# A change to a kernel

A Trainium2 kernel in Tile for eight cores. Each change is traced through the code before it is run; then its result is given, and at the end why.

## The inputs

From the reference program:

~~~python
kernel_name = 'mk_vit_tower_cls_d1_tok_img512_r4_51b2c3'
~~~

The reference program's inputs, by name, type and shape, before any split over the cores:

~~~text
x: bfloat16 [64, 3, 96, 96]
cls_tok: bfloat16 [1, 1, 128]
L0_tok_w: bfloat16 [128, 768]
L0_tok_b: bfloat16 [128]
L0_attn_Wq: bfloat16 [128, 128]
L0_attn_Wk: bfloat16 [128, 128]
L0_attn_Wv: bfloat16 [128, 128]
L0_attn_Wb: bfloat16 [8, 128]
L0_attn_mixing: bfloat16 [8, 128]
L0_attn_Wd: bfloat16 [128, 128]
L0_attn_bd: bfloat16 [128]
L0_ffn_g1: bfloat16 [128, 8]
L0_ffn_g2: bfloat16 [8, 128, 8]
L0_ffn_W1: bfloat16 [8, 8, 128, 256]
L0_ffn_b1: bfloat16 [8, 8, 256]
L0_ffn_W2: bfloat16 [8, 8, 256, 128]
L0_ffn_b2: bfloat16 [8, 8, 128]
~~~

## The kernel

This version passes the check below.

~~~python
import numpy as np
import concourse.bass as bass
import concourse.tile as tile
import ml_dtypes
from concourse import mybir
from concourse.dve_ops import TENSOR_MUL_SAT
from concourse.kernels.custom_comms.mesh import tile_mesh_allgather_device
BF = mybir.dt.bfloat16
F32 = mybir.dt.float32
F16 = mybir.dt.float16
I32 = mybir.dt.int32
ENG = mybir.EngineType
ALU = mybir.AluOpType
ACTF = mybir.ActivationFunctionType
X = mybir.AxisListType.X
L = 37
NB = 8
T = NB * L
TP = 100
NT = 3
NTOK = TP * NT
BIG = 3.0e38
LAG = 2
AHEAD = 3
SB = 16.0
def input_shard_spec():
    return {"x": (("core_a", "core_b", "hbm"), None, None, None)}
def kernel(tc: tile.TileContext, ins: dict, outs: list) -> None:
    nc = tc.nc
    out = outs[0]
    x = ins["x"]
    consts = np.zeros((128, 128), np.float32)
    consts[:, :128] = np.eye(128)
    ind = np.zeros((2, NTOK), np.float32)
    for t in range(T):
        ind[1 if t % L == 0 else 0, t] = 1.0
    consts_d = nc.inline_tensor(consts.astype(ml_dtypes.bfloat16), name="consts_tab")
    uc = np.ones((128, 3 * TP), np.float32)
    uc[:TP, :TP] = np.triu(np.ones((TP, TP)), 1) - 1000.0 * np.eye(TP)
    io = np.zeros((128, 304), np.float32)
    io[:, 0:300] = np.arange(300)[None, :] - 1000.0
    for t in range(NT):
        io[:, 300 + t] = np.arange(128) + 128 * t - 1000.0
    uc_d = nc.inline_tensor(uc.astype(ml_dtypes.bfloat16), name="uc_tab")
    io_d = nc.inline_tensor(io.astype(np.float16), name="io_tab")
    ind_d = nc.inline_tensor(ind.astype(ml_dtypes.bfloat16), name="ind_tab")
    from contextlib import ExitStack
    with ExitStack() as es:
        wp = es.enter_context(tc.sbuf_pool(name="wp", bufs=1))
        front = ExitStack()
        dp = es.enter_context(tc.tile_pool(name="dp", bufs=1, space=bass.MemoryType.DRAM))
        ph = es.enter_context(tc.psum_pool(name="ph", bufs=1))
        vp = es.enter_context(tc.sbuf_pool(name="vp", bufs=1))
        sp = front.enter_context(tc.sbuf_pool(name="sp", bufs=1))
        pp = es.enter_context(tc.psum_pool(name="pp", bufs=1))
        def bank(shape, dtype, name):
            return pp.tile(shape, dtype, name=name, tag="w", bufs=6)
        xs = sp.tile([96, 3, 768], BF, name="xs")
        xv = x.rearrange("b c (k r) w -> c b k (r w)", r=8)
        tokw = sp.tile([128, 768], BF, name="tokw")
        wqk = sp.tile([128, 2, 128], BF, name="wqk")
        wvd_in = sp.tile([128, 2, 128], BF, name="wvd_in")
        nc.scalar.dma_start(out=tokw[:], in_=ins["L0_tok_w"][:, :])
        for c in range(3):
            eng = (nc.sync, nc.scalar, nc.sync)[c]
            for b0 in range(0, 8, 8):
                eng.dma_start(out=xs[:, c, :], in_=xv[c])
        idb = wp.tile([128, 128], BF, name="idb")
        nc.gpsimd.dma_start(out=idb[:], in_=consts_d[:, :])
        bw = sp.tile([64, 2, 256], BF, name="bw")
        nc.gpsimd.dma_start(out=bw[:, 0, :], in_=ins["L0_ffn_b1"].rearrange("g e h -> (g e) h"))
        nc.gpsimd.dma_start(out=bw[:, 1, :], in_=ins["L0_ffn_W1"].rearrange("g e d h -> (g e) d h")[:, 127, :])
        mw = sp.tile([16, 128], BF, name="mw")
        nc.gpsimd.dma_start(out=mw[0:8], in_=ins["L0_attn_mixing"][:, :])
        nc.gpsimd.dma_start(out=mw[8:16], in_=ins["L0_attn_Wb"][:, :])
        indt = sp.tile([2, NTOK], BF, name="indt")
        nc.gpsimd.dma_start(out=indt[:], in_=ind_d[:, :])
        bc2 = sp.tile([2, 128], BF, name="bc2")
        nc.gpsimd.dma_start(out=bc2[0:1], in_=ins["L0_tok_b"][None, :])
        nc.gpsimd.dma_start(out=bc2[1:2], in_=ins["cls_tok"][0])
        nc.sync.dma_start(out=wqk[:, 0, :], in_=ins["L0_attn_Wq"][:, :])
        nc.sync.dma_start(out=wqk[:, 1, :], in_=ins["L0_attn_Wk"][:, :])
        nc.scalar.dma_start(out=wvd_in[:, 0, :], in_=ins["L0_attn_Wv"][:, :])
        nc.scalar.dma_start(out=wvd_in[:, 1, :], in_=ins["L0_attn_Wd"][:, :])
        bd = sp.tile([1, 128], BF, name="bd")
        nc.sync.dma_start(out=bd[:], in_=ins["L0_attn_bd"][None, :])
        gt = sp.tile([128, 72], F32, name="gt")
        gtb = sp.tile([128, 72], BF, name="gtb")
        nc.sync.dma_start(out=gtb[:, 0:8], in_=ins["L0_ffn_g1"][:, :])
        nc.sync.dma_start(out=gtb[:, 8:72].rearrange("d (g e) -> d g e", g=8), in_=ins["L0_ffn_g2"].rearrange("g d e -> d g e"))
        b2n = wp.tile([64, 128], BF, name="b2n")
        nc.sync.dma_start(out=b2n[:], in_=ins["L0_ffn_b2"].rearrange("g e h -> (g e) h"))
        uct = wp.tile([128, 3 * TP], BF, name="uct")
        nc.sync.dma_start(out=uct[:], in_=uc_d[:, :])
        iot = wp.tile([128, 304], F16, name="iot")
        nc.sync.dma_start(out=iot[:], in_=io_d[:, :])
        w1s, w2s = [], []
        for g in range(8):
            w1s.append(wp.tile([128, 8, 256], BF, name=f"w1_{g}"))
            w2s.append(wp.tile([128, 8, 2, 128], BF, name=f"w2_{g}"))
        nc.scalar.preload_act_table_set("natural_log_exp_and_others")
        ones = sp.tile([1, 128], BF, name="ones")
        nc.vector.memset(ones[:], 1.0)
        epst = sp.tile([128, 1], F32, name="epst")
        nc.vector.memset(epst[:], 1e-5)
        pT = sp.tile([128, 6, 3 * 128], BF, name="pT")
        nc.vector.memset(pT[:, :, 0:T].rearrange("p k (b l) -> p k b l", l=L)[:, :, :, 0], 0.0)
        nc.vector.memset(pT[:, :, T:], 0.0)
        onesE = sp.tile([128, 2, 2, 16], BF, name="onesE")
        nc.vector.memset(onesE[:], 0.0)
        nc.vector.memset(onesE[:, 0, 0, :], 1.0)
        nc.vector.memset(onesE[:, 1, 1, :], 1.0)
        xnT = sp.tile([128, 7 * L + 64 + 1], BF, name="xnT")
        nc.vector.memset(xnT[:, NTOK:], 0.0)
        AT = sp.tile([128, NB * 8 * L + 32], BF, name="AT")
        nc.vector.memset(AT[:, NB * 8 * L:], 0.0)
        ctxT = sp.tile([128, NTOK], BF, name="ctxT")
        nc.vector.memset(ctxT[:, T:], 0.0)
        vm = sp.tile([128, 2, 4, 4, 2, 16], BF, name="vm")
        nc.vector.memset(vm[:], 0.0)
        mine = wp.tile([128, NT, 128], BF, name="mine")
        every = wp.tile([128, 8, NT * 128], BF, name="every")
        nc.vector.memset(mine[:], 0.0)
        for g in range(2):
            nc.gpsimd.memset(w1s[g][:, 0, 0:1], 0.0)
        vrow = sp.tile([64, 256], BF, name="vrow")
        vra = sp.tile([64, 256], F32, name="vra")
        nc.gpsimd.tensor_scalar(vra[:], bw[:, 0, :], 1.0 / SB, None, op0=ALU.mult)
        nc.gpsimd.tensor_tensor(vrow[:], vra[:], bw[:, 1, :], op=ALU.subtract)
        vd = dp.tile([64, 256], BF, name="vd")
        nc.gpsimd.dma_start(out=vd[:], in_=vrow[:])
        for g in range(2, 8):
            nc.gpsimd.tensor_copy(w1s[g][0:64, 0, 0:1], vrow[:, 0:1])
        for g in range(8):
            nc.gpsimd.tensor_copy(w2s[g][0:64, 0, 0, 0:1], vrow[:, 0:1])
        def ztile(shape, dtype, name, val=0.0):
            t = wp.tile(shape, dtype, name=name)
            flat = t[:].rearrange("p " + " ".join("abc"[:len(shape) - 1]) + " -> p (" + " ".join("abc"[:len(shape) - 1]) + ")") if len(shape) > 2 else t[:]
            nc.gpsimd.memset(flat.bitcast(F32) if dtype == BF else flat, val)
            return t
        selg = ztile([128, NT, 8], BF, "selg")
        cg = ztile([128, NT, 192], BF, "cg")
        xb = ztile([128, NT, 128], BF, "xb")
        posP = ztile([128, NT, 8], F32, "posP", 5000.0)
        vbs = {}
        def load1(g):
            nc.sync.dma_start(out=w1s[g][:], in_=ins["L0_ffn_W1"][g].rearrange("e d h -> d e h"))
        def loadv(g):
            vbs[g] = vp.tile([128, 8, 256], BF, name="vb", tag="vb", bufs=3)
            nc.sync.dma_start(out=vbs[g][:], in_=vd[g * 8:(g + 1) * 8, :].partition_broadcast(128))
            nc.gpsimd.tensor_tensor(w1s[g][:], w1s[g][:], vbs[g][:], op=ALU.add)
        def load2(g):
            nc.sync.dma_start(out=w2s[g][:], in_=ins["L0_ffn_W2"][g].rearrange("e (p j) d -> p e j d", j=2))
        load1(0)
        load1(1)
        loadv(0)
        loadv(1)
        XgT = ztile([128, 8, NTOK], BF, "XgT")
        cTs = ztile([128, 8, NTOK], BF, "cTs")
        load1(2)
        load2(0)
        loadv(2)
        Ysb = ztile([128, 8, 384], BF, "Ysb")
        for g in range(3, 8):
            load1(g)
            loadv(g)
            load2(g - 2)
        load2(6)
        load2(7)
        DTb = ztile([128, 3, NT, 328], BF, "DTb")
        idf = sp.tile([128, 128], F32, name="idf")
        nid = sp.tile([100, 100], BF, name="nid")
        nc.vector.tensor_copy(idf[:], idb[:])
        nc.vector.tensor_scalar(nid[:], idb[0:100, 0:100], -1.0, None, op0=ALU.mult)
        pw = bank([128, 6, 128], BF, "pw")
        for k in range(6):
            nc.tensor.transpose(pw[:, k, :], tokw[:, k * 128:(k + 1) * 128], idb[:])
        wT = sp.tile([128, 6, 128], BF, name="wT")
        nc.scalar.copy(wT[:], pw[:])
        xr = sp.tile([96, 3, 6, 8, 16], BF, name="xr")
        for c in range(3):
            nc.vector.tensor_copy(xr[:, c], xs[:, c].rearrange("p (i w j) -> p w i j", i=8, w=6))
            pt = bank([128, 6, 96], BF, f"pt{c}")
            for w in range(6):
                nc.tensor.transpose(pt[:, w, :], xr[:, c, w].rearrange("p i j -> p (i j)"), idb[0:96, 0:96])
            ptv = pt.rearrange("p w (b k s) -> p s b k w", b=8, s=2)
            for s in range(2):
                for bh in range(2):
                    bs = slice(bh * 4, bh * 4 + 4)
                    dst = pT[:, c * 2 + s, bh * 4 * L:(bh * 4 + 4) * L].rearrange("p (b l) -> p b l", l=L)[:, :, 1:37].rearrange("p b (k w) -> p b k w", w=6)
                    if s == 0:
                        nc.vector.tensor_copy(dst, ptv[:, s, bs])
                    else:
                        nc.scalar.copy(dst, ptv[:, s, bs])
        h_ps = ph.tile([128, NT, 128], F32, name="h_ps", tag="h", bufs=1)
        first = True
        for k in range(6):
            for j in range(NT):
                nc.tensor.matmul(h_ps[:, j, :], lhsT=pT[:, k, j:384:NT], rhs=wT[:, k, :], start=first, stop=False, skip_group_check=True)
                first = False
        for j in range(NT):
            nc.tensor.matmul(h_ps[0:TP, j, :], lhsT=indt[:, j::NT], rhs=bc2[:], start=False, stop=True, skip_group_check=True)
        pm = bank([128, 16], BF, "pm")
        nc.tensor.transpose(pm[:], mw[:], idb[0:16, 0:16])
        mwT = sp.tile([128, 16], F32, name="mwT")
        nc.vector.tensor_scalar(mwT[:], pm[:], 0.25, None, op0=ALU.mult)
        wkm = sp.tile([128, 8, 128], BF, name="wkm")
        for h in range(8):
            nc.vector.tensor_scalar(wkm[:, h, :], wqk[:, 1, :], mwT[:, h:h + 1], None, op0=ALU.mult)
        M = sp.tile([128, 8, 128], BF, name="M")
        pMs = []
        for i in range(2):
            pM = bank([128, 4, 128], F32, f"pM{i}")
            nc.tensor.matmul(pM[:], lhsT=wqk[:, 0, :], rhs=wkm[:, i * 4:(i + 1) * 4, :], start=True, stop=True)
            pMs.append(pM)
        wvd = sp.tile([128, 2, 128], BF, name="wvd")
        pv = bank([128, 2, 128], BF, "pv")
        nc.tensor.transpose(pv[:, 0, :], wvd_in[:, 0, :], idb[:])
        nc.tensor.transpose(pv[:, 1, :], wvd_in[:, 1, :], idb[:])
        po = tc.keep_in_program_order
        def norm_stats(src, name, pin):
            st = wp.tile([TP, NT, 6], F32, name=name + "st")
            mv = wp.tile([TP, NT, 2], F32, name=name + "mv")
            lv = wp.tile([TP, NT], F32, name=name + "lv")
            rs = wp.tile([TP, NT], F32, name=name + "rs")
            for j in range(NT):
                pin(nc.vector.bn_stats(st[:, j, :], src[0:TP, j, :]))
                pin(nc.vector.bn_aggr(mv[:, j, :], st[:, j, :]))
            pin(nc.scalar.activation(lv[:], mv[:, :, 1], ACTF.Ln, bias=epst[0:TP, :]))
            pin(nc.scalar.activation(rs[:], lv[:], ACTF.Exp, scale=-0.5))
            return mv, rs
        xn = sp.tile([TP, NT, 128], BF, name="xn")
        mv1, rs1 = norm_stats(h_ps, "l1", lambda i: i)
        for i in range(2):
            tc.keep_in_program_order(nc.scalar.copy(M[:, i * 4:(i + 1) * 4, :], pMs[i][:]))
        tc.keep_in_program_order(nc.scalar.copy(wvd[:], pv[:]))
        for j in range(NT):
            nc.vector.tensor_scalar(xn[:, j, :], h_ps[0:TP, j, :], mv1[:, j, 0:1], rs1[:, j:j + 1], op0=ALU.subtract, op1=ALU.mult)
        pxt = bank([128, NT, TP], BF, "pxt")
        for j in range(NT):
            nc.tensor.transpose(pxt[:, j, :], xn[:, j, :], idb[0:TP, 0:TP])
        nc.vector.tensor_copy(xnT[:, 0:NTOK].rearrange("p (t j) -> p j t", j=NT), pxt[:])
        ATv = AT[:, 0:NB * 8 * L].rearrange("p (b h l) -> p b h l", b=NB, h=8)
        for h in range(8):
            pA = bank([128, T], F32, f"pA{h}")
            nc.tensor.matmul(pA[:], lhsT=M[:, h, :], rhs=xnT[:, 0:T], start=True, stop=True)
            pAv = pA.rearrange("p (b l) -> p b l", b=NB)
            if h % 2 == 0:
                nc.vector.tensor_scalar(ATv[:, :, h, :], pAv, mwT[:, 8 + h:9 + h], None, op0=ALU.add)
            else:
                nc.scalar.activation(ATv[:, :, h, :], pAv, ACTF.Identity, bias=mwT[:, 8 + h:9 + h])
        for j in range(NT):
            nc.tensor.matmul(h_ps[0:TP, j, :], lhsT=ones[:, 0:TP], rhs=bd[:], start=False, stop=False, skip_group_check=True)
        cen = sp.tile([128, 128], F32, name="cen")
        nc.vector.tensor_scalar(cen[:], idf[:], -1.0 / 128, None, op0=ALU.add)
        nc.vector.tensor_copy(gt[:], gtb[:])
        pgc = bank([128, 72], F32, "pgc")
        nc.tensor.matmul(pgc[:], lhsT=cen[:], rhs=gt[:], start=True, stop=True)
        gc = sp.tile([128, 72], F32, name="gc")
        nc.scalar.copy(gc[:], pgc[:])
        pvv = bank([128, 4, 128], F32, "pvv")
        for b in range(8):
            o = 64 * (b % 2)
            nc.tensor.matmul(pvv[o:o + 64, b // 2, :], lhsT=xnT[:, b * L:b * L + 64], rhs=wvd[:, 0, :], start=True, stop=True, tile_position=(0, o))
        mxs, PTs = [], []
        pSs, pSTs = [], []
        for i in range(4):
            pS = bank([128, 6, L], F32, f"pS{i}")
            for q in range(6):
                b, ch = 2 * i + q // 3, q % 3
                o = b * 8 * L + ch * 100
                nc.tensor.matmul(pS[:, q, :], lhsT=AT[:, o:o + 128], rhs=xnT[:, b * L:(b + 1) * L], start=True, stop=True)
            mx = sp.tile([100, 6], BF, name=f"mx{i}")
            nc.vector.tensor_reduce(mx[:], pS[0:100], axis=X, op=ALU.max)
            mxs.append(mx)
        pvw = pvv.rearrange("p i (h two c) -> p i h two c", two=2, c=16)
        nc.scalar.copy(vm[:, 0, :, :, 0, :], pvw[:, :, :, 0, :])
        nc.scalar.copy(vm[:, 1, :, :, 1, :], pvw[:, :, :, 1, :])
        pCD = [pp.tile([128, 2, 4, L], F32, name="pCD0", tag="y", bufs=1), bank([128, 2, 4, L], F32, "pCD1")]
        for i in range(4):
            pST = bank([128, 8 * L], F32, f"pST{i}")
            for u in range(2):
                b, o = 2 * i + u, 64 * u
                nc.tensor.matmul(pST[o:o + 64, :], lhsT=xnT[:, b * L:b * L + 64], rhs=AT[:, b * 8 * L:(b + 1) * 8 * L], start=True, stop=False, tile_position=(0, o), skip_group_check=True)
            for u in range(2):
                o = 64 * u
                for ch in range(3):
                    n = 100 if ch < 2 else 96
                    nc.tensor.matmul(pST[o:o + 64, ch * 100:ch * 100 + n], lhsT=mxs[i][:, u * 3 + ch:u * 3 + ch + 1].to_broadcast([100, 64]), rhs=nid[:, 0:n], start=False, stop=ch == 2, tile_position=(0, o), skip_group_check=True)
            if i % 2 == 0:
                PTs.append(sp.tile([128, 2, 8, L], BF, name=f"PT{i}"))
            nc.scalar.activation(PTs[i // 2][:, i % 2], pST.rearrange("p (h l) -> p h l", h=8), ACTF.Exp)
        def head_sums(which, i, n):
            for hq in range(4):
                for par in range(2):
                    for u in range(2):
                        o = 64 * u
                        lt = (vm[o:o + L, par, i, hq] if which == 0 else onesE[o:o + L, par]).rearrange("p a c -> p (a c)")
                        nc.tensor.matmul(pCD[u][32 * hq:32 * hq + 32, which, i:i + n, :], lhsT=lt, rhs=PTs[i // 2][o:o + L, i % 2:i % 2 + n, 2 * hq + par, :],
                                         start=par == 0, stop=par == 1, tile_position=(o, 32 * hq), skip_group_check=True)
        for i in range(0, 4, 2):
            head_sums(0, i, 1)
            head_sums(1, i, 2)
            head_sums(0, i + 1, 1)
        ctv = ctxT[:, 0:T].rearrange("p (i u l) -> p u i l", u=2, l=L)
        for u in range(2):
            rD = sp.tile([128, 4, L], F32, name=f"rD{u}")
            lD = sp.tile([128, 4, L], F32, name=f"lD{u}")
            nc.scalar.activation(lD[:], pCD[u][:, 1], ACTF.Ln)
            nc.scalar.activation(rD[:], lD[:], ACTF.Exp, scale=-1.0)
            nc.vector.tensor_tensor(ctv[:, u], pCD[u][:, 0], rD[:], op=ALU.mult)
        for j in range(NT):
            nc.tensor.matmul(h_ps[0:TP, j, :], lhsT=ctxT[:, j:NTOK:NT], rhs=wvd[:, 1, :], start=False, stop=True, skip_group_check=True)
        hS = [wp.tile([TP, 128], F32, name=f"hS{j}") for j in range(NT)]
        xfT = [wp.tile([128, TP], F32, name=f"xfT{j}") for j in range(NT)]
        pxf = [bank([128, TP], F32, f"pxf{j}") for j in range(NT)]
        for j in range(NT):
            po(nc.scalar.copy(hS[j][:], h_ps[0:TP, j, :]))
        for j in range(NT):
            po(nc.tensor.transpose(pxf[j][:], hS[j][:], idf[0:TP, 0:TP]))
        pl = bank([TP, NT, 72], F32, "pl")
        for j in range(NT):
            po((nc.scalar.copy if j == 1 else nc.vector.tensor_copy)(xfT[j][:], pxf[j][:]))
            po(nc.tensor.matmul(pl[:, j, :], lhsT=xfT[j][:], rhs=gc[:], start=True, stop=True))
        st2, mv2 = wp.tile([TP, NT, 6], F32, name="st2"), wp.tile([TP, NT, 2], F32, name="mv2")
        lv2, rs2 = wp.tile([TP, NT], F32, name="lv2"), wp.tile([TP, NT], F32, name="rs2")
        mx8 = wp.tile([TP, NT, 8], F32, name="mx8")
        def stats(j):
            po(nc.vector.bn_stats(st2[:, j, :], hS[j][:]))
            po(nc.vector.bn_aggr(mv2[:, j, :], st2[:, j, :]))
        stats(0)
        stats(1)
        for j in range(NT):
            po(nc.vector.max(mx8[:, j, :], pl[:, j, 0:8]))
        po(nc.vector.tensor_tensor(selg[0:TP], pl[:, :, 0:8], mx8[:, :, 1:2].to_broadcast([TP, NT, 8]), op=ALU.is_ge))
        stats(2)
        po(nc.scalar.activation(lv2[:], mv2[:, :, 1], ACTF.Ln, bias=epst[0:TP, :]))
        po(nc.scalar.activation(rs2[:], lv2[:], ACTF.Exp, scale=-0.5))
        plv = pl.rearrange("p j (r e) -> p j r e", e=8)
        def rt(name, R, last=8):
            return wp.tile([TP, NT, R, last] if last else [TP, NT, R], F32, name=name)
        cntI = wp.tile([1, 4, 8], I32, name="cntI")
        cntF = wp.tile([1, 3, 8], F32, name="cntF")
        ppos = bank([TP, 4, 8], F32, "ppos")
        def slots():
            po(nc.tensor.matmul(ppos[:, 0:3, :], lhsT=uct[0:TP, 0:TP], rhs=selg[0:TP], start=True, stop=False, skip_group_check=True))
            for i in range(NT):
                po(nc.tensor.matmul(ppos[:, i + 1:4, :], lhsT=uct[0:TP, TP:2 * TP], rhs=selg[0:TP, i:i + 1, :].to_broadcast([TP, 3 - i, 8]), start=False, stop=i == 2, skip_group_check=True))
        def slots_out():
            po(nc.vector.tensor_copy(posP[0:TP], ppos[:, 0:3, :]))
            po(nc.vector.tensor_scalar(cntI[:, 1], ppos[0:1, 3, :], 48.0, None, op0=ALU.max))
        slots2 = [lambda t=t: po(nc.vector.tensor_scalar(cntF[:, t], cntI[:, 1], 128.0 * (t + 1), None, op0=ALU.is_gt)) for t in range(2)] + [
            lambda: po(nc.vector.tensor_scalar(cntI[:, 2:4], cntF[:, 0:2], 124.0, 4.0, op0=ALU.mult, op1=ALU.add)),
            lambda: po(nc.vector.tensor_tensor(cntF[:, 2], cntF[:, 0], cntF[:, 1], op=ALU.add)),
            lambda: po(nc.vector.tensor_scalar(cntI[:, 0], cntF[:, 2], 128.0, 128.0, op0=ALU.mult, op1=ALU.add))]
        why = "computed as max(count, 48) with a count of at most 300, as 4 or 128, or as 128, 256 or 384"
        regs = {}
        used = {}
        def pin_new(start):
            ins = nc.cur_bb.bb.instructions
            new = [i for i in ins[start:]]
            last = {}
            for i in ins[:start]:
                last[i.engine] = i
            for i in new:
                p = last.get(i.engine)
                if p is not None:
                    tc.add_manual_dep(i, p.name, mybir.DependencyInfo(mybir.DependencyClass.NoSync, mybir.DependencyReason.DATA), reason="program order")
                last[i.engine] = i
        def load_regs(engs, row, keys, lo, hi, why):
            n = len(keys)
            start = len(nc.cur_bb.bb.instructions)
            for eng, e in engs:
                _, vals = nc.values_load_multi_w_load_instructions(cntI[0:1, row:row + n, :].rearrange("p r g -> p (r g)"), engines=[eng], min_val=lo, max_val=hi, skip_runtime_bounds_check_because=why)
                base = used.get(eng, 0)
                used[eng] = base + 8 * n
                for q in range(2 * n):
                    rs = [e.shape_register(base + q * 4 + i) for i in range(4)]
                    e.move_shape(rs, [[(1, vals[q * 4 + i])] for i in range(4)])
                    for i in range(4):
                        regs[eng, keys[q // 2], (q % 2) * 4 + i] = rs[i]
            pin_new(start)
        def rP(ap, g):
            return ap.shape_from_register(regs[ENG.PE, "n", g])
        def rA(ap, g, key="n"):
            return ap.shape_from_register(regs[ENG.Activation, key, g])
        def rV(ap, g, key="n"):
            return ap.shape_from_register(regs[ENG.DVE, key, g])
        pb = wp.tile([128, 8, NTOK], F16, name="pb")
        D = wp.tile([128, 8, NT, NTOK], BF, name="D")
        def onehot(g):
            for j in range(NT):
                po(nc.vector.tensor_scalar(rV(D[:, g, j, :], g), rV(iot[:, 0:NTOK], g), posP[:, j, g:g + 1], None, op0=ALU.is_equal))
        def dispatch(g, alloc):
            px = alloc([128, NTOK], F32, "px")
            for j in range(NT):
                po(nc.tensor.matmul(rP(px[:], g), lhsT=xb[:, j, :], rhs=rP(D[:, g, j, :], g), start=j == 0, stop=j == NT - 1))
            po(nc.scalar.activation(rA(XgT[:, g, :], g), rA(px[:], g), ACTF.Copy))
        def slot_gates(g, alloc):
            pg = alloc([128, NTOK], F32, "pg")
            for j in range(NT):
                po(nc.tensor.matmul(rP(pg[:], g), lhsT=cg[:, j, 8 * g:8 * g + 128], rhs=rP(D[:, g, j, :], g), start=j == 0, stop=j == NT - 1))
            po(nc.scalar.activation(rA(cTs[0:8, g, :], g), rA(pg[0:8, :], g), ACTF.Copy))
        def posbc_mm(g, alloc):
            pq = alloc([128, NTOK], F32, "pq")
            for j in range(NT):
                po(nc.tensor.matmul(pq[:, j * TP:NTOK], lhsT=selg[:, j, g:g + 1].to_broadcast([128, 128]), rhs=uct[:, 0:NTOK - j * TP], start=j == 0, stop=j == NT - 1, skip_group_check=True))
            return lambda: po(nc.scalar.copy(pb[:, g, :], pq[:]))
        def posbc(g, alloc):
            posbc_mm(g, alloc)()
        tt, V, A = nc.vector.tensor_tensor, nc.vector, nc.scalar
        def bc8(ap, R):
            return ap.unsqueeze(3).to_broadcast([TP, NT, R, 8])
        class Level2:
            def __init__(self, r0, r1, nm):
                self.r0, self.R = r0, r1 - r0
                R = self.R
                self.lg = plv[:, :, r0:r1, :]
                self.m1, self.m2, self.den, self.rden, self.c1 = (rt(q + nm, R, 0) for q in ("m1", "m2", "den", "rden", "c1"))
                self.lz, self.ez, self.t2, self.sel, self.cu = (rt(q + nm, R) for q in ("lz", "ez", "t2", "sel", "cu"))
            def peak(self):
                po(V.tensor_reduce(self.m1[:], self.lg, axis=X, op=ALU.max))
            def diff(self):
                po(tt(self.lz[:], self.lg, bc8(self.m1[:], self.R), op=ALU.subtract))
            def exps(self):
                for j in range(NT):
                    po(A.activation(self.ez[:, j], self.lz[:, j], ACTF.Exp, scale=rs2[:, j:j + 1]))
            def tail(self):
                R, r = self.R, self.r0 - 1
                return [
                    lambda: po(V.scalar_tensor_tensor(self.t2[:], self.lz[:], 0.0, self.ez[:], op0=ALU.is_lt, op1=ALU.mult)),
                    lambda: po(V.tensor_reduce(self.m2[:], self.t2[:], axis=X, op=ALU.max)),
                    lambda: po(tt(self.sel[:], self.ez[:], bc8(self.m2[:], R), op=ALU.is_ge)),
                    lambda: po(V.tensor_scalar(self.den[:], self.m2[:], 1.0, None, op0=ALU.add)),
                    lambda: po(tt(self.cu[:], self.sel[:], self.ez[:], op=ALU.mult)),
                    lambda: po(V.reciprocal(self.rden[:], self.den[:])),
                    lambda: po(tt(self.c1[:], w1g[:, :, r:r + R], self.rden[:], op=ALU.mult)),
                    lambda: po(tt(cg[0:TP, :, 8 * r:8 * (r + R)].rearrange("p j (g e) -> p j g e", e=8), self.cu[:], bc8(self.c1[:], R), op=ALU.mult)),
                ]
        w1g = wp.tile([TP, NT, 8], F32, name="w1g")
        lza, ezA, cuA = (wp.tile([TP, NT, 8], F32, name=q) for q in ("lza", "ezA", "cuA"))
        denA, rdenA, nmr = (wp.tile([TP, NT], F32, name=q) for q in ("denA", "rdenA", "nmr"))
        g3 = [TP, NT, 8]
        slots()
        B0, B1, B2 = Level2(1, 3, "b"), Level2(3, 5, "c"), Level2(5, 9, "d")
        B0.peak()
        po(tt(lza[:], pl[:, :, 0:8], mx8[:, :, 0:1].to_broadcast(g3), op=ALU.subtract))
        B0.diff()
        B0.exps()
        slots_out()
        po(tt(lza[:], lza[:], rs2.unsqueeze(2).to_broadcast(g3), op=ALU.mult))
        po(V.scalar_tensor_tensor(nmr[:], mv2[:, :, 0], -1.0, rs2[:], op0=ALU.mult, op1=ALU.mult))
        po(A.activation(ezA[:], lza[:], ACTF.Exp))
        plS = rt("plS", 6)
        po(A.copy(plS[:], plv[:, :, 3:9, :]))
        B1.lg, B2.lg = plS[:, :, 0:2], plS[:, :, 2:6]
        load_regs(((ENG.Activation, nc.scalar),), 1, ["n"], 4, 384, why)
        for j in range(NT):
            po(A.activation(xb[0:TP, j, :], h_ps[0:TP, j, :], ACTF.Identity, scale=rs2[:, j:j + 1], bias=nmr[:, j:j + 1]))
        for j in range(NT):
            po(V.tensor_scalar(D[:, 0, j, :], iot[:, 0:NTOK], posP[:, j, 0:1], None, op0=ALU.is_equal))
        cps = [posbc_mm(0, lambda sh, dt, nm: pp.tile(sh, dt, name=nm, tag="y", bufs=1))] + [posbc_mm(i, bank) for i in range(1, 5)]
        tA = [
            lambda: po(tt(cuA[:], selg[0:TP], ezA[:], op=ALU.mult)),
            lambda: po(V.tensor_reduce(denA[:], cuA[:], axis=X, op=ALU.add)),
            lambda: po(V.reciprocal(rdenA[:], denA[:])),
            lambda: po(tt(w1g[:], cuA[:], rdenA.unsqueeze(2).to_broadcast(g3), op=ALU.mult)),
        ]
        tB = B0.tail()
        def fix():
            po(V.tensor_scalar(xb[0:TP, :, 127], xb[0:TP, :, 127], SB, None, op0=ALU.add))
        for f in (slots2[0], tA[0], tB[0], slots2[1], tA[1], tB[1], tA[2], slots2[2], tB[2], tA[3], tB[3], slots2[3], tB[4], fix, tB[5], slots2[4], tB[6], tB[7]):
            f()
        load_regs(((ENG.PE, nc.tensor),), 1, ["n"], 4, 384, why)
        cps[0]()
        dispatch(0, bank)
        cps[1]()
        load_regs(((ENG.DVE, nc.vector),), 0, ["y", "n"], 4, 384, why)
        slot_gates(0, bank)
        load_regs(((ENG.PE, nc.tensor),), 2, ["t1", "t2"], 4, 384, why)
        onehot(1)
        onehot(2)
        cps[2]()
        dispatch(1, bank)
        slot_gates(1, bank)
        for c in cps[3:]:
            c()
        front.close()
        hp = es.enter_context(tc.sbuf_pool(name="hp", bufs=1))
        misc = side = bank
        iof = wp.tile([128, NT], F32, name="iof")
        nc.vector.tensor_copy(iof[:], iot[:, 300:303])
        Xes, hs, ys, DTs = {}, {}, {}, {}
        Yts = [wp.tile([128, NT, 128], BF, name=f"Yt{i}") for i in range(2)]
        for t in Yts:
            nc.gpsimd.memset(t.rearrange("p t d -> p (t d)").bitcast(F32), 0.0)
        def gate(k):
            g, e = k // 8, k % 8
            if e == 0:
                Xes[g] = hp.tile([128, 8, NTOK], BF, name="Xe", tag="Xe", bufs=2)
            pc = misc([128, NTOK], F32, "pc")
            po(nc.tensor.matmul(rP(pc[:], g), lhsT=idb[:, e:e + 1].to_broadcast([128, 128]), rhs=rP(cTs[:, g, :], g), start=True, stop=True))
            po(nc.vector.custom_op(TENSOR_MUL_SAT, out=rV(Xes[g][:, e, :], g), in0=rV(pc[:], g), in1=rV(XgT[:, g, :], g), s0=BIG, s1=-BIG))
        def layer1(k):
            g, e = k // 8, k % 8
            w1v = w1s[g].rearrange("d e (p j) -> d e j p", j=2)
            h = hs[k] = hp.tile([128, 2, NTOK], BF, name="h", tag="h", bufs=5)
            for j in range(2):
                z = misc([128, NTOK], F32, "z")
                po(nc.tensor.matmul(rP(z[:], g), lhsT=w1v[:, e, j, :], rhs=rP(Xes[g][:, e, :], g), start=True, stop=True))
                po(nc.scalar.activation(rA(h[:, j, :], g), rA(z[:], g), ACTF.Relu))
        def layer2(k):
            g, e = k // 8, k % 8
            if e == 0:
                ys[g] = pp.tile([128, NTOK], F32, name="yg", tag="y", bufs=1)
            h = hs.pop(k)
            for j in range(2):
                po(nc.tensor.matmul(rP(ys[g][:], g), lhsT=w2s[g][:, e, j, :], rhs=rP(h[:, j, 0:NTOK], g), start=e == 0 and j == 0, stop=e == 7 and j == 1, skip_group_check=True))
            if e == 7:
                po(nc.scalar.activation(rA(Ysb[:, g, 0:NTOK], g), rA(ys[g][:], g), ACTF.Copy))
        def onehot_t(g):
            DT = DTs[g] = DTb[:, g % 3]
            for t in range(NT):
                po(nc.vector.tensor_scalar(DT[:, t, 0:NTOK], pb[:, g, :], iof[:, t:t + 1], None, op0=ALU.is_equal))
        def flip(g):
            pY = side([128, NT, 128], BF, "pY")
            for t in range(NT):
                po(nc.tensor.transpose(pY[:, t, :], Ysb[:, g, t * 128:(t + 1) * 128], idb[:]))
            po(nc.vector.tensor_copy(rV(Yts[g % 2].rearrange("p t d -> p (t d)"), g, "y"), rV(pY.rearrange("p t d -> p (t d)"), g, "y")))
        def combine(g):
            for t in range(NT):
                for j in range(NT):
                    lhsT = DTs[g][:, t, j * TP:j * TP + 128]
                    o, r = h_ps[:, j, :], Yts[g % 2][:, t, :]
                    if t > 0:
                        rg = regs[ENG.PE, f"t{t}", g]
                        o, r = o.shape_from_register(rg), r.shape_from_register(rg)
                    po(nc.tensor.matmul(o, lhsT=lhsT, rhs=r, start=False, stop=True, skip_group_check=True))
        def bias2():
            pcT = side([64, NT, TP], BF, "pcT")
            for j in range(NT):
                po(nc.tensor.transpose(pcT[:, j, :], cg[0:TP, j, 0:64], idb[0:TP, 0:TP]))
            cT = hp.tile([64, NT, TP], BF, name="cT")
            po(nc.vector.tensor_copy(cT[:], pcT[:]))
            return cT
        def bias2b(cT):
            for j in range(NT):
                po(nc.tensor.matmul(h_ps[0:TP, j, :], lhsT=cT[:, j, :], rhs=b2n[:], start=False, stop=True, skip_group_check=True))
        cTb = {}
        def b2a():
            cTb[0] = bias2()
        sides = {}
        def at(k, f, *args):
            sides.setdefault(k, []).append(lambda: f(*args))
        at(0, B1.peak)
        at(0, B1.diff)
        at(0, B1.exps)
        for i, f in enumerate(B1.tail()):
            at(1 + i // 2, f)
        at(2, dispatch, 2, side)
        at(5, slot_gates, 2, side)
        at(6, onehot, 3)
        at(7, B2.peak)
        at(8, B2.diff)
        at(8, B2.exps)
        for i, f in enumerate(B2.tail()):
            at(10 + i // 2, f)
        at(17, b2a)
        at(19, lambda: bias2b(cTb[0]))
        for g in range(1, 6):
            at(8 * g + 2, dispatch, g + 2, side)
            at(8 * g + 4, slot_gates, g + 2, side)
        for g in range(4, 8):
            at(8 * (g - 3) + 5, onehot, g)
        for g, k in ((5, 4), (6, 20), (7, 22)):
            at(k, posbc, g, side)
        for k in range(AHEAD):
            gate(k)
        for k in range(64 + LAG + 8):
            g, e = k // 8, k % 8
            if k + AHEAD < 64:
                gate(k + AHEAD)
            if k < 64:
                layer1(k)
            for f in sides.get(k, ()):
                f()
            if e == 1 and 0 < g <= 8:
                onehot_t(g - 1)
            if e == LAG + 1 and 0 < g <= 8:
                flip(g - 1)
            if e == LAG + 3 and 0 < g <= 8:
                combine(g - 1)
            if LAG <= k < 64 + LAG:
                layer2(k - LAG)
        nc.vector.tensor_copy(mine[0:TP], h_ps[0:TP])
        tile_mesh_allgather_device(tc, every[:], mine.rearrange("p j d -> p (j d)"), "R p f -> S p R f", replica_groups=[list(range(8))])
        ov = out.rearrange("(r b) l d -> r (b l) d", r=8)
        n = T // NT
        nc.sync.dma_start(out=ov[:, 0:n * NT, :].rearrange("r (p j) d -> p r (j d)", j=NT), in_=every[0:n])
        nc.scalar.dma_start(out=ov[:, n * NT:T, :].rearrange("r (p j) d -> p r (j d)", p=1), in_=every[n:n + 1, :, 0:(T - n * NT) * 128])
~~~

## The check

Each version is built for the chip and then run in the instruction-level simulator with its race detector on. The run must end, and the outputs must be finite and agree with the reference within bounds. A version can fail by a data race, a semaphore race, a deadlock, NaN or inf, wrong values, a read of memory that it has not written, or a refusal by the build. The simulator fills memory that was never written with NaN and refuses most reads of bytes that still belong to an earlier tile. Tile gives a tile its slot at its first write; tiles of one tag take their slots in the order in which the code first writes them, while other ready work may be reordered; a deadlock over slots is found when the kernel is built. The race detector takes semaphore waits and drains, with what follows from them, as order. Queue order serves between TensorE's matmuls and transposes, except in the row-tile case below; on another engine it does not order a compute instruction's write after an earlier compute instruction's read, whatever the distance. It also counts as data races, when nothing orders them, two engines on one PSUM bank and 32-partition quadrant, reads included; two matmuls from different row tiles of one tiling mode into one bank and quadrant; and two Pool instructions in which different Q7 cores both read or both write the same 16 partitions, the cores being counted from each operand's start partition. A wait on an engine's compute instruction covers its earlier compute instructions. Most reads of SBUF or PSUM bytes last written under another tensor's name are refused, padding included.

## Change 1, to the kernel above

~~~diff
--- before.py
+++ after.py
@@ -155,19 +155,21 @@
         load1(1)
         loadv(0)
         loadv(1)
+        D = ztile([128, 8, NT * NTOK], BF, "D").rearrange("p g (j n) -> p g j n", j=NT)
         XgT = ztile([128, 8, NTOK], BF, "XgT")
         cTs = ztile([128, 8, NTOK], BF, "cTs")
         load1(2)
         load2(0)
         loadv(2)
         Ysb = ztile([128, 8, 384], BF, "Ysb")
+        Yts = ztile([128, 8, 384], BF, "Yts").rearrange("p g (t d) -> p g t d", t=NT)
         for g in range(3, 8):
             load1(g)
             loadv(g)
             load2(g - 2)
         load2(6)
         load2(7)
-        DTb = ztile([128, 3, NT, 328], BF, "DTb")
+        DTb = ztile([128, 2, NT * NTOK + 32], BF, "DTb")
         idf = sp.tile([128, 128], F32, name="idf")
         nid = sp.tile([100, 100], BF, name="nid")
         nc.vector.tensor_copy(idf[:], idb[:])
@@ -339,7 +341,7 @@
         plv = pl.rearrange("p j (r e) -> p j r e", e=8)
         def rt(name, R, last=8):
             return wp.tile([TP, NT, R, last] if last else [TP, NT, R], F32, name=name)
-        cntI = wp.tile([1, 4, 8], I32, name="cntI")
+        cntI = wp.tile([1, 5, 8], I32, name="cntI")
         cntF = wp.tile([1, 3, 8], F32, name="cntF")
         ppos = bank([TP, 4, 8], F32, "ppos")
         def slots():
@@ -348,12 +350,13 @@
                 po(nc.tensor.matmul(ppos[:, i + 1:4, :], lhsT=uct[0:TP, TP:2 * TP], rhs=selg[0:TP, i:i + 1, :].to_broadcast([TP, 3 - i, 8]), start=False, stop=i == 2, skip_group_check=True))
         def slots_out():
             po(nc.vector.tensor_copy(posP[0:TP], ppos[:, 0:3, :]))
-            po(nc.vector.tensor_scalar(cntI[:, 1], ppos[0:1, 3, :], 48.0, None, op0=ALU.max))
-        slots2 = [lambda t=t: po(nc.vector.tensor_scalar(cntF[:, t], cntI[:, 1], 128.0 * (t + 1), None, op0=ALU.is_gt)) for t in range(2)] + [
-            lambda: po(nc.vector.tensor_scalar(cntI[:, 2:4], cntF[:, 0:2], 124.0, 4.0, op0=ALU.mult, op1=ALU.add)),
+            po(nc.vector.tensor_scalar(cntI[:, 2], ppos[0:1, 3, :], 48.0, None, op0=ALU.max))
+        slots2 = [lambda t=t: po(nc.vector.tensor_scalar(cntF[:, t], cntI[:, 2], 128.0 * (t + 1), None, op0=ALU.is_gt)) for t in range(2)] + [
+            lambda: po(nc.vector.tensor_scalar(cntI[:, 3:5], cntF[:, 0:2], 124.0, 4.0, op0=ALU.mult, op1=ALU.add)),
             lambda: po(nc.vector.tensor_tensor(cntF[:, 2], cntF[:, 0], cntF[:, 1], op=ALU.add)),
-            lambda: po(nc.vector.tensor_scalar(cntI[:, 0], cntF[:, 2], 128.0, 128.0, op0=ALU.mult, op1=ALU.add))]
-        why = "computed as max(count, 48) with a count of at most 300, as 4 or 128, or as 128, 256 or 384"
+            lambda: po(nc.vector.tensor_scalar(cntI[:, 1], cntF[:, 2], 128.0, 128.0, op0=ALU.mult, op1=ALU.add)),
+            lambda: po(nc.vector.tensor_scalar(cntI[:, 0], cntF[:, 2], 1.0 * NTOK, 1.0 * NTOK, op0=ALU.mult, op1=ALU.add))]
+        why = "computed as max(count, 48) with a count of at most 300, as 4 or 128, as 128, 256 or 384, or as 300, 600 or 900"
         regs = {}
         used = {}
         def pin_new(start):
@@ -386,8 +389,6 @@
             return ap.shape_from_register(regs[ENG.Activation, key, g])
         def rV(ap, g, key="n"):
             return ap.shape_from_register(regs[ENG.DVE, key, g])
-        pb = wp.tile([128, 8, NTOK], F16, name="pb")
-        D = wp.tile([128, 8, NT, NTOK], BF, name="D")
         def onehot(g):
             for j in range(NT):
                 po(nc.vector.tensor_scalar(rV(D[:, g, j, :], g), rV(iot[:, 0:NTOK], g), posP[:, j, g:g + 1], None, op0=ALU.is_equal))
@@ -401,13 +402,6 @@
             for j in range(NT):
                 po(nc.tensor.matmul(rP(pg[:], g), lhsT=cg[:, j, 8 * g:8 * g + 128], rhs=rP(D[:, g, j, :], g), start=j == 0, stop=j == NT - 1))
             po(nc.scalar.activation(rA(cTs[0:8, g, :], g), rA(pg[0:8, :], g), ACTF.Copy))
-        def posbc_mm(g, alloc):
-            pq = alloc([128, NTOK], F32, "pq")
-            for j in range(NT):
-                po(nc.tensor.matmul(pq[:, j * TP:NTOK], lhsT=selg[:, j, g:g + 1].to_broadcast([128, 128]), rhs=uct[:, 0:NTOK - j * TP], start=j == 0, stop=j == NT - 1, skip_group_check=True))
-            return lambda: po(nc.scalar.copy(pb[:, g, :], pq[:]))
-        def posbc(g, alloc):
-            posbc_mm(g, alloc)()
         tt, V, A = nc.vector.tensor_tensor, nc.vector, nc.scalar
         def bc8(ap, R):
             return ap.unsqueeze(3).to_broadcast([TP, NT, R, 8])
@@ -454,12 +448,11 @@
         plS = rt("plS", 6)
         po(A.copy(plS[:], plv[:, :, 3:9, :]))
         B1.lg, B2.lg = plS[:, :, 0:2], plS[:, :, 2:6]
-        load_regs(((ENG.Activation, nc.scalar),), 1, ["n"], 4, 384, why)
+        load_regs(((ENG.Activation, nc.scalar),), 2, ["n"], 4, 900, why)
         for j in range(NT):
             po(A.activation(xb[0:TP, j, :], h_ps[0:TP, j, :], ACTF.Identity, scale=rs2[:, j:j + 1], bias=nmr[:, j:j + 1]))
         for j in range(NT):
             po(V.tensor_scalar(D[:, 0, j, :], iot[:, 0:NTOK], posP[:, j, 0:1], None, op0=ALU.is_equal))
-        cps = [posbc_mm(0, lambda sh, dt, nm: pp.tile(sh, dt, name=nm, tag="y", bufs=1))] + [posbc_mm(i, bank) for i in range(1, 5)]
         tA = [
             lambda: po(tt(cuA[:], selg[0:TP], ezA[:], op=ALU.mult)),
             lambda: po(V.tensor_reduce(denA[:], cuA[:], axis=X, op=ALU.add)),
@@ -469,31 +462,21 @@
         tB = B0.tail()
         def fix():
             po(V.tensor_scalar(xb[0:TP, :, 127], xb[0:TP, :, 127], SB, None, op0=ALU.add))
-        for f in (slots2[0], tA[0], tB[0], slots2[1], tA[1], tB[1], tA[2], slots2[2], tB[2], tA[3], tB[3], slots2[3], tB[4], fix, tB[5], slots2[4], tB[6], tB[7]):
+        for f in (slots2[0], tA[0], tB[0], slots2[1], tA[1], tB[1], tA[2], slots2[2], tB[2], tA[3], tB[3], slots2[3], tB[4], fix, tB[5], slots2[4], tB[6], slots2[5], tB[7]):
             f()
-        load_regs(((ENG.PE, nc.tensor),), 1, ["n"], 4, 384, why)
-        cps[0]()
+        load_regs(((ENG.PE, nc.tensor),), 2, ["n"], 4, 900, why)
         dispatch(0, bank)
-        cps[1]()
-        load_regs(((ENG.DVE, nc.vector),), 0, ["y", "n"], 4, 384, why)
+        load_regs(((ENG.DVE, nc.vector),), 0, ["d", "y", "n"], 4, 900, why)
         slot_gates(0, bank)
-        load_regs(((ENG.PE, nc.tensor),), 2, ["t1", "t2"], 4, 384, why)
+        load_regs(((ENG.PE, nc.tensor),), 3, ["t1", "t2"], 4, 900, why)
         onehot(1)
         onehot(2)
-        cps[2]()
         dispatch(1, bank)
         slot_gates(1, bank)
-        for c in cps[3:]:
-            c()
         front.close()
         hp = es.enter_context(tc.sbuf_pool(name="hp", bufs=1))
         misc = side = bank
-        iof = wp.tile([128, NT], F32, name="iof")
-        nc.vector.tensor_copy(iof[:], iot[:, 300:303])
         Xes, hs, ys, DTs = {}, {}, {}, {}
-        Yts = [wp.tile([128, NT, 128], BF, name=f"Yt{i}") for i in range(2)]
-        for t in Yts:
-            nc.gpsimd.memset(t.rearrange("p t d -> p (t d)").bitcast(F32), 0.0)
         def gate(k):
             g, e = k // 8, k % 8
             if e == 0:
@@ -519,19 +502,22 @@
             if e == 7:
                 po(nc.scalar.activation(rA(Ysb[:, g, 0:NTOK], g), rA(ys[g][:], g), ACTF.Copy))
         def onehot_t(g):
-            DT = DTs[g] = DTb[:, g % 3]
+            pD = side([128, NT * NTOK], BF, "pD")
             for t in range(NT):
-                po(nc.vector.tensor_scalar(DT[:, t, 0:NTOK], pb[:, g, :], iof[:, t:t + 1], None, op0=ALU.is_equal))
+                m = min(128, NTOK - t * 128)
+                for j in range(NT):
+                    po(nc.tensor.transpose(pD[0:m, t * NTOK + j * TP:t * NTOK + (j + 1) * TP], D[0:TP, g, j, t * 128:t * 128 + m], idb[0:TP, 0:TP]))
+            po(nc.vector.tensor_copy(rV(DTb[:, g % 2, 0:NT * NTOK], g, "d"), rV(pD[:], g, "d")))
         def flip(g):
             pY = side([128, NT, 128], BF, "pY")
             for t in range(NT):
                 po(nc.tensor.transpose(pY[:, t, :], Ysb[:, g, t * 128:(t + 1) * 128], idb[:]))
-            po(nc.vector.tensor_copy(rV(Yts[g % 2].rearrange("p t d -> p (t d)"), g, "y"), rV(pY.rearrange("p t d -> p (t d)"), g, "y")))
+            po(nc.vector.tensor_copy(rV(Yts[:, g].rearrange("p t d -> p (t d)"), g, "y"), rV(pY.rearrange("p t d -> p (t d)"), g, "y")))
         def combine(g):
             for t in range(NT):
                 for j in range(NT):
-                    lhsT = DTs[g][:, t, j * TP:j * TP + 128]
-                    o, r = h_ps[:, j, :], Yts[g % 2][:, t, :]
+                    lhsT = DTb[:, g % 2, t * NTOK + j * TP:t * NTOK + j * TP + 128]
+                    o, r = h_ps[:, j, :], Yts[:, g, t, :]
                     if t > 0:
                         rg = regs[ENG.PE, f"t{t}", g]
                         o, r = o.shape_from_register(rg), r.shape_from_register(rg)
@@ -572,8 +558,6 @@
             at(8 * g + 4, slot_gates, g + 2, side)
         for g in range(4, 8):
             at(8 * (g - 3) + 5, onehot, g)
-        for g, k in ((5, 4), (6, 20), (7, 22)):
-            at(k, posbc, g, side)
         for k in range(AHEAD):
             gate(k)
         for k in range(64 + LAG + 8):
~~~

### Trace

1. The diff, in order.
 - `D` moves into a Pool-zeroed tile [128, 8, 900], viewed as `p g j n`.
 - `Yts` becomes a zeroed [128, 8, 384] tile, one slice per group, instead of two alternating tiles.
 - `DTb` becomes [128, 2, 932], indexed by `g % 2`.
 - `cntI` grows to 5 rows: 0 = d (300/600/900), 1 = y (128/256/384), 2 = count, 3 and 4 = t1 and t2. `slots2[5]` is new.
 - `pb`, the old `D`, all `posbc` code, `cps`, `iof` and the late `Yts` memsets go.
 - The `load_regs` rows shift, the upper limit becomes 900, and DVE gains key "d".
 - `onehot_t` now makes nine PE transposes of `D` into a tag "w" bank `pD`, followed by one DVE copy with "d" columns.
 - `flip` and `combine` use the new indices.

2. Are the zeroed tiles well formed? `ztile` flattens a three-dimensional shape and bitcasts to fp32. Elements per partition: D 7200, Yts 3072, DTb 1864, all even. `.rearrange` then gives D[p, g, j, n] with 300 columns per j. Bytes: D is 14400 as before, pb loses 4800, Yts goes from 1536 to 6144, DTb from 5904 to 3728. The net is about 2.3 KB less, so space is not at issue.

3. Who writes `D` before the transposes? Pool zeroes all of it. `D[:, 0, j, :]` gets 300 columns, and `onehot(g)` writes n = max(count, 48) columns. The transposes read `D[0:TP, g, j, t * 128:t * 128 + m]`, beyond n as well; those columns hold the memset's zeros. The old `D` had no memset, so this read rests on the new one. The zeros are also the right values, since no token has a slot past its group's count.

4. Is the transposed content the same one-hot? Before, DT[p, t, tok] was 1 where token tok has slot 128t + p. Now column t*300 + j*100 + i, row p, is D[i, g, j, 128t + p]. For g=0, j=1, i=7, a token in slot 130 gives t=1, p=2, column 407. `combine` takes `t * NTOK + j * TP` = 400 at that point, and output row 7 of h_ps[:, 1]. It agrees.

5. Operand rules for the transposes: input [100, m] bf16, identity [100, 100], output [m, 100] bf16. `pD` is 900 × 2 = 1800 bytes, inside one 2 KiB bank. The Trainium skill's PSUM page says a transpose of 2-byte elements writes aligned word pairs; each run is 100 elements from a byte offset that is a multiple of 200, so every pair is an aligned word. Each transpose overwrites and accumulates nothing, so cleared bits in this bank do no harm. The input spans 100 partitions from 0, so no second row tile is in use.

6. Are all bytes read from `pD` written? m is 128, 128, then min(128, 300 − 256) = 44. Columns 0..599 are written on all 128 partitions, columns 600..899 only on partitions 0..43. The copy reads `rV(pD[:], g, "d")`, 128 partitions by d columns.
 - d=300 or 600: all read bytes are written.
 - d=900: partitions 44..127 of columns 600..899 are read although this tile never wrote them. That would be a refused read.
 When is d 900? `cntF[:, t]` is count > 128(t + 1), so both must hold: count > 256 in one group out of 300 token columns.

7. Can a count exceed 256? `selg` marks two groups of eight per token (`is_ge` against the second maximum), so the mean is about 75. A group would need some 86 per cent of all tokens. The drawn inputs are not printed. With tokens that differ by patch this is far off, but a strong component common to all tokens could raise one group. It remains a data-dependent hole.

8. Stale data in `DTb`. Group 2 with d=300 overwrites only columns 0..299 of slot 0; columns 300..899 may hold group 0's ones. `combine` for t=1 uses the t1 shape, 4 columns here, with `Yts[:, g, 1, :]`. Group 2's slice of Yts is private, and `flip` with y=128 writes only t=0, so t=1 is still zero. Finite stale values times zero add nothing. Had Yts still alternated over two tiles, old group rows would multiply old ones; the eight slices close that.

9. Bounds in `combine`: the last lhsT starts at 600 + 200 = 800 and ends at 928, within 932; the final 32 columns are zeroed. For t=0, j=2 the columns 300..327 belong to t=1 and go to h_ps rows 100..127, which `mine[0:TP]` never reads. All are finite.

10. Inside a used t, are the extra Yts rows clean? `Ysb` is zeroed and written for n columns, so slots beyond n transpose to zero. For count 130: y=256, d=600, t1=128, t2=4. Blocks 0 and 1 are fresh, and block 2 meets zero Yts. The settings agree.

11. Registers. ACT and PE load "n" from row 2, written in `slots_out` before either load. DVE loads rows 0..2 after `slots2[5]`, which the loop issues before `tB[7]`. PE loads rows 3..4 for t1 and t2. DVE now takes 24 shape registers (`used` 0 to 24); PE already takes 8 + 16 = 24 in the passing kernel. Do 24 values in one DVE load fit? The Trainium skill does not say, and the largest printed load before was 16. A limit of 900 above a 300-wide AP is the same kind as 384 above 128, which built for t1.

12. Slots and order. `posbc` took tag "y" once and several "w" banks; those uses vanish together with their readers. pD is first written at k=9, 17, ..., 65, after that step's `gate`, `layer1` and sides, whose banks have readers issued earlier under `po`. Its own reader, the DVE copy, follows at once and needs only those nine transposes and work issued earlier. Later `flip` at k=11 takes a different bank in turn. No reader sits behind a request that waits for it, so no slot cycle appears.

13. The two DTb slots: `onehot_t(0)` at k=9, `combine(0)` at k=13, `onehot_t(2)` at k=25. The write-after-read goes from PE to DVE on one tile, which the dependency tracking covers with a wait. The last: `onehot_t(7)` at k=65, `flip` at 67, `combine` at 69, and the loop ends at 73.

14. DVE reads bf16 from PSUM into SBUF, which the PSUM page allows for any dtype at element alignment. GpSimd touches none of it. The PE transposes and the DVE copy share pD's bank only through dependencies on the same tile.

15. Weighing. The one real hole is d=900, where unwritten rows of pD would be read; it depends on a group with more than 256 tokens and would show as a read of unwritten memory. The larger register load on DVE is a lesser doubt. Everything else closes. The riskiest new access, the transpose of `D` columns past n, is closed by `D = ztile(...)`. The forecast is a pass, with G as the alternative if routing is strongly skewed.

Verdict before the run: it passes the check (chance of passing: 77 in 100).

### Result

The version read memory that it had not written, or went out of bounds.

~~~text
concourse.bass_interp.WorkerFailure: Worker process crashed during simulation: 1 (exit code 1), 2 (exit code 1), 3 (exit code 1), 4 (exit code 1), 5 (exit code 1), 6 (exit code 1), 7 (exit code 1), 8 (exit code 1)
Worker 1 raised RuntimeError: Attempt to read data for psum tensor pD_1378 (id: 135) accessed memory that's potentially conflicting with
- pM1_357 (line 57, id: 8)
(The other workers' errors are in this exception's `raised`, and on stderr.)
~~~

## Trying a fix

Step 6 found this: with d = 900 the DVE copy out of `pD_1378` reads columns 600..899 on partitions 44..127, which no transpose writes. Those bytes still belong to `pM1_357`. The third block is to get all 128 rows, zero past slot 299; zero padding in `D` supplies them.

~~~diff
--- before.py
+++ after.py
@@ -156,5 +156,6 @@
         loadv(0)
         loadv(1)
-        D = ztile([128, 8, NT * NTOK], BF, "D").rearrange("p g (j n) -> p g j n", j=NT)
+        Dw = ztile([128, 8, NT * 384], BF, "D").rearrange("p g (j n) -> p g j n", j=NT)
+        D = Dw[:, :, :, 0:NTOK]
         XgT = ztile([128, 8, NTOK], BF, "XgT")
         cTs = ztile([128, 8, NTOK], BF, "cTs")
@@ -505,7 +506,6 @@
             pD = side([128, NT * NTOK], BF, "pD")
             for t in range(NT):
-                m = min(128, NTOK - t * 128)
                 for j in range(NT):
-                    po(nc.tensor.transpose(pD[0:m, t * NTOK + j * TP:t * NTOK + (j + 1) * TP], D[0:TP, g, j, t * 128:t * 128 + m], idb[0:TP, 0:TP]))
+                    po(nc.tensor.transpose(pD[:, t * NTOK + j * TP:t * NTOK + (j + 1) * TP], Dw[0:TP, g, j, t * 128:(t + 1) * 128], idb[0:TP, 0:TP]))
             po(nc.vector.tensor_copy(rV(DTb[:, g % 2, 0:NT * NTOK], g, "d"), rV(pD[:], g, "d")))
         def flip(g):
~~~

All nine transposes now write 128 partitions, so every d reads only bytes of `pD`. Columns 300..383 of each padded row stay zero from the Pool memset, and every other use keeps the 300-column view. The cost is 4032 bytes per partition, about 1.7 KB above the passing kernel, which should fit. The remaining risk is a numerical or ordering fault that the refused read hid, since the run stopped at this copy. Chance of passing: 83 in 100.

The patched version passed the check.

The run confirms that nine full-height transposes remove the refused read; the patched version was not run on a chip. The patch cures the fault: the bytes are now written, with zeros past slot 299. It gives up 4032 bytes per partition of `D` and the 44-row third block, and keeps the change otherwise. The passing run shows no second fault behind the refused read.

## Why change 1 failed

The check's rule decides: most reads of bytes last written under another tensor's name are refused, and this DVE copy is such a read. The old `onehot_t` was protected because its compare read `pb[:, g, :]`, which `nc.scalar.copy(pb[:, g, :], pq[:])` had written in full on all 128 partitions.

The message prints no register value, but the code settles it. Two choices per token make about 600 over eight groups (equal logits can add a few), so some group has n near 75 or below. There `z` is written and read through registers for n columns only; a check of the full 300 would meet another tile's bytes in the passing kernel. The check thus follows the register, and d was 900: some group held more than 256 tokens.

The unwritten columns are bytes 1200..1799, above the 1200 bytes of `z`, `pc` and `px`, so an old full-bank tile can survive there.

On a chip, d = 900 would copy stale halves of fp32 words into `DTb`. Finite values meet zero rows of `Yts`; a NaN pattern need not vanish. With d at most 600 the copy out of `pD` reads nothing stale.

The trace in hindsight. Step 6 named the exact bytes: "partitions 44..127 of columns 600..899 are read although this tile never wrote them". Step 7 then played them down, though it kept "a data-dependent hole": "the mean is about 75" and "this is far off". A mean bounds no single group, and no inputs were printed. The code pointed the other way: `why` allows "300, 600 or 900", and `slots2` provides for counts above 256.

Step 9's "All are finite" is unsupported for d = 900: `DTb` rows 44..127 would then hold leftover bits in columns 600..899. Step 15 calls the transpose of `D` past n the riskiest new access; the copy out of `pD` was riskier. The space, register-row and slot steps stand; the patched version keeps the DVE load of 24 values that step 11 doubted, and passes.

To carry over. When a short last block writes fewer partitions of a PSUM tile than one later copy reads, count the copy's full register-bounded extent against the written rectangle; do not excuse the gap by guessing that the inputs never reach the upper register value.
